# A change to a kernel

A Trainium2 kernel in raw Bass for eight cores. Each change is traced through the code before it is run; then its result is given, and at the end why.

## The inputs

From the reference program:

~~~python
kernel_name = 'mk_decoder_preln_d1_seqx_r8_8889a7'
~~~

The reference program's inputs, by name, type and shape, before any split over the cores:

~~~text
x: float32 [8, 256, 256]
ctx_2048: float32 [8, 1601, 256]
L0_attn_Wq: float32 [256, 2048]
L0_attn_Wk: float32 [256, 512]
L0_attn_Wv: float32 [256, 512]
L0_attn_Wo: float32 [2048, 256]
L0_xattn_q_w: float32 [256, 256]
L0_xattn_q_b: float32 [256]
L0_xattn_k_w: float32 [256, 256]
L0_xattn_k_b: float32 [256]
L0_xattn_v_w: float32 [256, 256]
L0_xattn_v_b: float32 [256]
L0_xattn_k_img_w: float32 [256, 256]
L0_xattn_k_img_b: float32 [256]
L0_xattn_v_img_w: float32 [256, 256]
L0_xattn_v_img_b: float32 [256]
L0_xattn_o_w: float32 [256, 256]
L0_xattn_o_b: float32 [256]
L0_xattn_norm_q_w: float32 [256]
L0_xattn_norm_k_w: float32 [256]
L0_xattn_norm_k_img_w: float32 [256]
L0_ffn_Wr: float32 [256, 8]
L0_ffn_Wg: float32 [8, 256, 256]
L0_ffn_Wu: float32 [8, 256, 256]
L0_ffn_Wd: float32 [8, 256, 256]
~~~

## The kernel

This version passes the check below. Parts that the changes do not touch are left out, as marked.

~~~python
import concourse.bass as bass
from concourse import mybir
from contextlib import ExitStack
F32 = mybir.dt.float32
BF16 = mybir.dt.bfloat16
F32R = mybir.dt.float32r
I32 = mybir.dt.int32
ALU = mybir.AluOpType
ACT = mybir.ActivationFunctionType
X_AXIS = mybir.AxisListType.X
P = 128
CORES, S, D = 8, 256, 256
NT = S // P
FT = D // P
LN_EPS, RMS_EPS = 1e-5, 1e-6
HQ, HKV, HD, WIN = 16, 4, 128, 64
NBLK = S // WIN
NSTEP = NBLK * 2
P_RING = 4
NH, XD = 16, 16
N_TXT, N_IMG = 1344, 257
NKEY = N_TXT + N_IMG
KT_TILES = -(-NKEY // P)
LAST = NKEY - (KT_TILES - 1) * P
MIX = N_TXT // P
HALF = N_TXT - MIX * P
NG = 4
HH = NH // 2
PHASES = [(0, 0), (1, 0), (0, 1), (1, 1)]
NPH = len(PHASES)
XSTEP = NPH * KT_TILES
PARTS = [(0, 0), (1, 0), (2, 0), (0, 1), (1, 1), (0, 2), (1, 2)]
QSLOT = [(0, 3), (3, 5), (5, 7)]
NPART = len(PARTS)
KROWS = XD * NPART
XROWS = KROWS + 2
MAXN = N_TXT // 3
MAX_CHUNKS = [(0, MAXN), (MAXN, MAXN), (2 * MAXN, MAXN), (N_TXT, N_IMG)]
NCHK = len(MAX_CHUNKS)
NO_SCORE = -3e38
XP_RING = 3
KW_RING = 3
CHUNKS = [(0, 2), (2, 4), (4, 6), (6, 8), (8, 10), (10, 11), (11, 13)]
NCH = len(CHUNKS)
NORM_BATCHES = [(0, 6), (6, 13)]
VW = XD + 1
E, F = 8, 256
W_RING = 4
W_RAW = 2
NEWTON = 3
def kinds_of(t):
    return [(0, 0, P)] if t < MIX else [(0, 0, HALF), (1, HALF, P)] if t == MIX else [(1, 0, key_count(t))]
def chunk_of(t):
    return next((j, t - t0) for j, (t0, t1) in enumerate(CHUNKS) if t0 <= t < t1)
def v_slots(t):
    return (t,) if t < MIX else (MIX, MIX + 1) if t == MIX else (t + 1,)
def key_count(t):
    return LAST if t == KT_TILES - 1 else P
def chunk_keys(j):
    return CHUNKS[j][0] * P, min(CHUNKS[j][1] * P, NKEY)
def key_kinds(j):
    k0, k1 = chunk_keys(j)
    return [(w, max(k0, a), min(k1, b)) for w, a, b in ((0, 0, N_TXT), (1, N_TXT, NKEY)) if max(k0, a) < min(k1, b)]
COPIED = [(0, 2, 3, 5, 6), (3,), (3,), (3,)]
COPIES = [(ph, h) for ph in range(NPH) for h in COPIED[ph]]
def maxima(ph):
    out, behind = [], []
    for h in range(HH):
        units = [("mx", ph, h, c) for c in range(NCHK)]
        out += units[:2] + behind + units[2:]
        behind = [("hm", ph, h)] if h in COPIED[ph] else []
    return out + behind
FRONT = [(("ak", 0), 0), (("ak", 1), 1), (("aq", 0), 1), (("aq", 1), 1), (("ak", 2), 1), (("ak", 3), 2), (("vt", 0), 1), (("vt", 1), 0),
         (("aq", 2), 1), (("aq", 3), 2), (("aq", 4), 1), (("kind",), 0), (("aq", 5), 1), (("aq", 6), 0), (("aq", 7), 0)]
class Context:
    def __init__(self):
        self.made, self.squared = 0, 0
        self.after = [(6, g) for g in ([("kr", 0)], [], [("sc", 0)], [("kt", 0), ("sc", 1), ("ks", 0)],
                                       [("kp", 0), ("kt", 1), ("sc", 2), ("ks", 1)], [("kp", 1), ("kt", 2), ("ks", 2)])]
        self.after += [(13, g) for g in ([("kr", 1), ("kp", 2)], [], [("sc", 3)], [("kt", 3), ("sc", 4)],
                                         [("ks", 3), ("kt", 4), ("sc", 5)], [("ks", 4), ("kt", 5), ("kp", 3), ("sc", 6)],
                                         [("ks", 5), ("kt", 6), ("kp", 4)], [("ks", 6), ("kp", 5)],
                                         [("kp", 6), ("krow", 0), ("kd", 0), ("kd", 1)])]
    def product(self):
        t = self.made
        self.made += 1
        j, i = chunk_of(t)
        last = t + 1 == CHUNKS[j][1]
        return [("kk", t)] + self.squares(t) + ([("ct", j + 2)] if last and j + 2 < NCH else [])
    def squares(self, until):
        out = [("sq", t) for t in range(self.squared, until)]
        self.squared = until
        return out
    def next(self):
        if not self.after or self.after[0][0] > self.made:
            return []
        need, group = self.after.pop(0)
        return (self.squares(need) if self.squared < need else []) + group
def schedule():
    context = Context()
    ev = [("ln",), ("ct", 0)] + context.product() + [("xt",), ("ct", 1)]
    for e, keys in FRONT:
        for _ in range(keys):
            ev += context.product()
        ev += [e] + context.next()
    early = maxima(0)
    values = [("vv", t) for t in range(KT_TILES)]
    def some(n):
        return [early.pop(0) for _ in range(min(n, len(early)))]
    behind = {3: [("o", 0, 0), ("o", 0, 1)], 4: [("o", 0, 2), ("o", 0, 3), ("x1", 0)], 5: [("xa", 0), ("xT", 0)], 6: [("q", 0), ("qsq", 0)],
# ... lines 111 to 123 left out
    ev += [("o", 1, 0), ("o", 1, 1), ("v", NSTEP - 1), ("qx", 0, 0), ("qx", 0, 1)]
    ev += [("o", 1, 2), ("qx", 0, 2), ("qx", 0, 3)] + some(8) + [("o", 1, 3)] + some(4) + [("x1", 1)]
    ev += some(5) + [("xa", 1)] + some(2) + [("xT", 1)] + some(2) + [("q", 1), ("qsq", 1)]
    ev += some(len(early)) + [("mred", 0), ("mpost", 0), ("qr", 1), ("wd", 0), ("wd", 1), ("wrd",), ("xb", 0), ("xb", 1), ("vb",)]
    mid = {s: [] for s in range(XSTEP)}
    end = {s: [] for s in range(XSTEP + 1)}
    for ph in range(1, NPH):
        s0, s1 = max(0, KT_TILES * (ph - 1) - 3), KT_TILES * ph - 3
        units = maxima(ph)
        for i, e in enumerate(units):
            at, part = divmod(i * (s1 - s0) * 3 // len(units), 3)
            (mid if part == 0 else end)[s0 + at].append(e)
        end[s1 - 1] += [("mred", ph)]
        end[s1] += [("mpost", ph)]
    for at, steps in ((2, [("qx", 1, 0), ("qx", 1, 1)]), (4, [("qx", 1, 2), ("qx", 1, 3)])):
        end[at] += steps
    for ph in range(NPH - 1):
        mid[KT_TILES * (ph + 1) + 2] += [("otr", ph)]
    for at, steps in ((30, [("atr", 0)]), (32, [("oproj", 0)]), (33, [("ln3", 0)]), (35, [("cT", 0)])):
        end[at] += steps
    for e, at in ((0, 14), (1, 24), (2, 32), (3, 40)):
        end[at] += [("ws", e), ("wd", e + W_RAW)]
    end[45] += [("wr",)]
# ... lines 147 to 150 left out
        if s and s % KT_TILES == 0:
            ev += [("oev", s // KT_TILES - 1)]
        ev += end[s]
    ev += [("pv", XSTEP - 1), ("oev", NPH - 1), ("otr", NPH - 1), ("atr", 1), ("oproj", 1), ("ln3", 1), ("cT", 1)]
    for e in range(E + 1):
        if e < E:
            ev += [("gu", e)]
# ... lines 158 to 166 left out
                ev += [("wd", e - 1 + W_RING + W_RAW)]
    return ev
SCHEDULE = schedule()
MISC1 = dict.fromkeys(("ct", "kk", "kt", "xT", "q", "qx", "mx", "mpost"), (6, 7))
MISC3 = dict.fromkeys(("mx", "mpost", "xT", "q", "qx", "otr", "atr", "oproj", "cT"), (4, 5, 7))
BANKS = [MISC1 | dict.fromkeys(("xt", "ak", "aq", "vt", "v", "vv"), (4, 5)) | {"s": (0, 1), "t": (2, 3)},
         MISC1 | {"v": (4,), "vv": (4,), "o": (5,), "s": (0, 1), "t": (2, 3), "mx": (0, 1, 2, 3)},
         MISC3 | {"st": (0, 2), "gu": (0, 2), "router": (7,), "dn": (4, 5)}]
O_BANK = 6
def bank_uses():
    used, turn, place, stretch, before = [0] * 8, {}, {}, 0, None
# ... lines 178 to 190 left out
PLACE, USED_BEFORE = bank_uses()
def decoder_layer(nc, a, out):
    ctx = ExitStack()
    with ctx:
        def sb(name, shape, dt=F32, stack=ctx):
            return stack.enter_context(nc.sbuf_tensor(name, shape, dt))
        def sem(name):
            return ctx.enter_context(nc.semaphore(name))
        X = sb("X", [P, NT, D])
        ident = sb("ident", [P, P])
# ... lines 201 to 212 left out
        Vc = sb("Vc", [P, KT_TILES + 1, NH, VW])
        ks01_wq = sb("ks01_wq", [P, 4 * NKEY])
        ks23_made = sb("ks23_made", [P, 4 * NKEY])
        KS = [m[:, :].bitcast(BF16).rearrange("p (g h n) -> p g h n", g=2, h=4) for m in (ks01_wq, ks23_made)]
# ... lines 217 to 219 left out
        QS = sb("QS", [P, NG, 4, S], BF16)
# ... lines 221 to 226 left out
        qparts = sb("qparts", [P, NT, NH, NPART, XD], BF16)
        sumsq_q = sb("sumsq_q", [P, NT])
        q_rstd = sb("q_rstd", [P, NT])
        xmax = sb("xmax", [P, NPH, HH, NCHK])
        mtop = sb("mtop", [P, 2, HH])
        mneg = sb("mneg", [P, 2 * HH])
        mT = sb("mT", [2 * HH, P], BF16)
        junk = sb("junk", [P, D])
        with ExitStack() as sa:
            XT = sb("XT", [P, FT, S], stack=sa)
# ... lines 237 to 242 left out
            XN = made[:, at[4] + 2 * D:at[4] + 2 * D + NT * D].rearrange("p (t n) -> p t n", t=NT)
# ... lines 244 to 248 left out
            VT = wv_vt[:, FT * HKV * HD:].rearrange("p (h n) -> p h n", h=HKV)
            kw = wv_vt[:, 0:KW_RING * FT * 2 * P].rearrange("p (r f n) -> p r f n", r=KW_RING, f=FT)
            wo = sb("wo", [P, HQ, D], stack=sa)
            QT = sb("QT", [P, NBLK, HQ, WIN], stack=sa)
            KT = sb("KT", [P, HKV, S], stack=sa)
            V = sb("V", [P, 3, HKV * HD], stack=sa)
            PA = sb("PA", [P, P_RING, 512], stack=sa)
            PT = sb("PT", [P, 2, 512], stack=sa)
            wk = PA[:, 0:2, :].rearrange("p r n -> p (r n)").rearrange("p (f n) -> p f n", f=FT)
            maskf = PT[:, 0, 0:3 * P].rearrange("p (m n) -> p m n", m=3)
            OT = sb("OT", [P, HQ, S], stack=sa)
# ... lines 260 to 269 left out
        with ExitStack() as sc:
            attnT = sb("attnT", [P, FT, S], stack=sc)
            XN3 = sb("XN3", [P, NT, D], stack=sc)
# ... lines 273 to 276 left out
            PX = sb("PX", [P, XP_RING, 2, 512], stack=sc)
            Osb = sb("Osb", [P, 2, S], stack=sc)
            copied = sb("copied", [P, 2, NCHK - 1, MAXN], BF16, stack=sc)
            attn = sb("attn", [P, NT, D], stack=sc)
            oinv = sb("oinv", [P, 2, 2, 4], stack=sc)
            otmp = sb("otmp", [P, 2, 2, 64], stack=sc)
# ... lines 283 to 295 left out
        psum = ctx.enter_context(nc.psum_tensor("psum", [P, 8, 512], F32))
# ... lines 297 to 312 left out
        kind_cast, kind_rows = sem("kind_cast"), [sem(f"kind_rows{i}") for i in range(2)]
# ... lines 314 to 321 left out
        copied_part, copied_max = sem("copied_part"), sem("copied_max")
        mneg_ready, m_rows = sem("mneg_ready"), sem("m_rows")
        pv_done, o_evac, attn_part = sem("pv_done"), sem("o_evac"), sem("attn_part")
# ... lines 325 to 327 left out
        c_xn, c_xhi, c_shift, c_exp = sem("c_xn"), sem("c_xhi"), sem("c_shift"), sem("c_exp")
# ... lines 329 to 331 left out
        def wait_full(eng, *e):
            b, n = PLACE[e]
            eng.wait_ge(bank_full[b], n + 1)
        def wait_read(eng, *e):
            b, n = PLACE[e]
            eng.wait_ge(bank_free[b], n + 1)
        def wait_all_read(eng, steps):
            last = {}
            for e in steps:
                b, n = PLACE[e]
                last[b] = max(last.get(b, 0), n + 1)
            for b, n in sorted(last.items()):
                eng.wait_ge(bank_free[b], n)
        def link_on(eng, semaphore):
            count = [0]
            def link(ins):
                count[0] += 1
                ins.then_inc(semaphore, 1)
                eng.wait_ge(semaphore, count[0])
            return link
        @block.sync
        def _(sp):
            def load_heads(w, n, h0, h1, done):
                sp.dma_start(w[:, :, h0 * HD:h1 * HD],
                             a[n][:, h0 * HD:h1 * HD].rearrange("(f p) n -> p f n", p=P)).then_inc(done, 16)
            def wt(name):
                return a[name].rearrange("(f p) n -> p f n", p=P)
            c_ = a["ctx"]
            def load_text(t0, t1, done):
                sp.dma_start(ctxk[:, t0:t1, :], c_[N_IMG + t0 * P:N_IMG + t1 * P, :].rearrange("(t p) d -> p t d", p=P)).then_inc(done, 16)
# ... lines 362 to 364 left out
            def load_keys(i, s):
                sp.dma_start(xk_w[i], wt(f"wT_k{s}")).then_inc(load_xk[i], 16)
                sp.dma_start(xk_b[i], a[f"L0_xattn_k{s}_b"].partition_broadcast(P)).then_inc(load_xk_b[i], 16)
# ... lines 368 to 397 left out
            for e in SCHEDULE:
                kind_, arg = e[0], e[1:]
                if kind_ == "krow":
# ... lines 401 to 406 left out
                    else:
                        wait_read(sp, "xt")
                        wait_all_read(sp, [("kk", t) for t in range(KT_TILES)])
                        wait_all_read(sp, [("vv", t) for t in range(KT_TILES)])
                    sp.dma_start(KS[half][KROWS:XROWS, :, :, :].rearrange("p g h n -> p (g h) n"),
                                 kind[:, :].unsqueeze(1).to_broadcast([2, NH // 2, NKEY])).then_inc(kind_rows[half], 16)
                elif kind_ == "kd":
                    g = arg[0]
                    half, r = divmod(g, 2)
                    for i, (pk, _) in enumerate(PARTS):
                        sp.dma_start(KS[half][XD * i:XD * (i + 1), r, :, :], kp[64 * r:64 * r + 64, pk, half, :]).then_inc(ks_loaded[g], 16)
                elif kind_ == "mpost":
                    wait_read(sp, *e)
                    half, qt = PHASES[arg[0]]
                    sp.dma_start(QS[KROWS:XROWS, 2 * half:2 * half + 2, :, qt * P:(qt + 1) * P].rearrange("p g h n -> p (g h) n"),
                                 mT[:, :]).then_inc(m_rows, 16)
                elif kind_ == "wrd":
                    sp.dma_start(wr[:, :, :], a["L0_ffn_Wr"].rearrange("(f p) n -> p f n", p=P)).then_inc(load_r, 16)
                    sp.dma_start(tri[:, :, :], a["c_tri"]).then_inc(load_r, 16)
# ... lines 426 to 439 left out
        def _(pe):
            def product(dst, stationary, moving, first, last):
                for k, (s_, m_) in enumerate(((0, 0), (0, 1), (1, 0))):
                    mm = pe.matmul(dst, stationary(s_), moving(m_), start=first and k == 0, stop=last and k == 2)
                return mm
            def project(dst, w, head):
                for f in range(FT):
                    mm = pe.matmul(dst, w[:, f, head * HD:(head + 1) * HD], XT[:, f, :], start=(f == 0), stop=(f == FT - 1))
                return mm
            pe.wait_ge(load_ident, 16)
            OBv = bank[O_BANK].rearrange("p (k q) -> p k q", k=2)
            for e in SCHEDULE:
# ... lines 452 to 578 left out
                                       identb[:, :], start=True, stop=True)
                    mm.then_inc(done, 1)
                elif kind_ == "mx":
                    ph, h, c = arg
                    half, qt = PHASES[ph]
                    g = 2 * half + h // 4
                    if (h % 4, c) == (0, 0):
                        pe.wait_ge(ks_loaded[g], 16 * NPART)
                        wait_read(pe, "qx", qt, g)
                    k0, kn = MAX_CHUNKS[c]
                    pe.matmul(dst[:, 0:kn], QS[0:KROWS, g, h % 4, qt * P:(qt + 1) * P], KS[half][0:KROWS, h // 4, h % 4, k0:k0 + kn],
                              start=True, stop=True).then_inc(done, 1)
                elif kind_ == "mpost":
                    pe.wait_ge(mneg_ready, arg[0] + 1)
                    pe.transpose(dst[0:2 * HH, 0:P], mneg[:, :], ident[:, :]).then_inc(done, 1)
                elif kind_ == "st":
                    s = arg[0]
                    ph, t = divmod(s, KT_TILES)
                    half, qt = PHASES[ph]
                    kn = key_count(t)
                    if s < 2:
                        pe.wait_ge(bank_free[b + 1], USED_BEFORE[b + 1])
                    if s == 0 or s == KT_TILES:
                        pe.wait_ge(kind_rows[half], 16)
                    if t == 0:
                        pe.wait_ge(m_rows, 16 * (ph + 1))
                    for h in range(HH):
                        mm = pe.matmul(psum[0:kn, b + h // 4, (h % 4) * P:(h % 4 + 1) * P], KS[half][0:XROWS, h // 4, h % 4, t * P:t * P + kn],
                                       QS[0:XROWS, 2 * half + h // 4, h % 4, qt * P:(qt + 1) * P], start=True, stop=True)
                    mm.then_inc(done, 1)
                elif kind_ == "pv":
                    s = arg[0]
                    ph, t = divmod(s, KT_TILES)
                    half = PHASES[ph][0]
                    kn = key_count(t)
                    if s == 0:
                        pe.wait_ge(bank_free[O_BANK], USED_BEFORE[O_BANK])
                        wait_all_read(pe, [("vv", k) for k in range(KT_TILES)])
                    if t == 0 and ph:
                        pe.wait_ge(o_evac, ph)
                    wait_read(pe, "st", s)
                    for v in v_slots(t):
                        for h in range(HH):
                            gg, r = divmod(h, 4)
                            mm = pe.matmul(OBv[32 * r:32 * r + VW, v // (MIX + 1), gg * P:(gg + 1) * P], Vc[0:kn, v, HH * half + h, :],
                                           PX[0:kn, s % XP_RING, gg, r * P:(r + 1) * P],
                                           start=(v == 0 and gg == 0), stop=(v == KT_TILES and gg == 1), skip_group_check=True,
                                           tile_position=(0, 32 * r))
                    mm.then_inc(pv_done, 1)
                elif kind_ == "otr":
                    pe.wait_ge(o_evac, arg[0] + 1)
                    for kd in range(2):
                        for gg in range(2):
                            o = (2 * kd + gg) * P
                            mm = pe.transpose(dst[:, o:o + P], Osb[:, kd, gg * P:(gg + 1) * P], ident[:, :])
                    mm.then_inc(done, 1)
                elif kind_ == "atr":
                    u = arg[0]
                    pe.wait_ge(attn_part, 2 * (u + 1))
                    for f in range(FT):
                        mm = pe.transpose(dst[:, f * P:(f + 1) * P], attn[:, u, f * P:(f + 1) * P], ident[:, :])
                    mm.then_inc(done, 1)
                elif kind_ == "oproj":
                    u = arg[0]
                    pe.wait_ge(load_xo, 32)
                    wait_read(pe, "atr", u)
                    for f in range(FT):
                        mm = pe.matmul(dst[:, 0:D], attnT[:, f, u * P:(u + 1) * P], xo_w[:, f, :], start=(f == 0), stop=(f == FT - 1))
                    mm.then_inc(done, 1)
                elif kind_ == "cT":
                    u = arg[0]
                    pe.wait_ge(c_xn, u + 1)
                    for f in range(FT):
                        mm = pe.transpose(dst[:, f * P:(f + 1) * P], XN3[:, u, f * P:(f + 1) * P], ident[:, :])
                    mm.then_inc(done, 1)
# ... lines 654 to 660 left out
                elif kind_ == "gu":
                    ex = arg[0]
                    if ex == 0:
                        wait_all_read(pe, [("cT", u) for u in range(NT)])
                    pe.wait_ge(w_lo, ex + 1)
                    for j in range(2):
# ... lines 667 to 680 left out
        def _(act):
            act.wait_ge(sums_cleared, 2)
            for e in SCHEDULE:
# ... lines 684 to 752 left out
                elif kind_ == "xT":
                    u = arg[0]
                    wait_full(act, *e)
                    act.activation(xT[:, :, u * P:(u + 1) * P], src[:, 0:D].rearrange("p (f n) -> p f n", f=FT), ACT.Copy).then_inc(done, 1)
                elif kind_ == "qsq":
                    u = arg[0]
                    wait_read(act, "q", u)
                    if u == 0:
                        act.wait_ge(sq_done, KT_TILES)
                    else:
                        act.wait_ge(qsq_done, u)
                    act.activation(junk[:, :], qraw[:, u, :], ACT.Square, accum_out=sumsq_q[:, u:u + 1]).then_inc(qsq_done, 1)
                elif kind_ == "qr":
                    u = arg[0]
                    for i, (s0, s1) in enumerate(QSLOT):
                        act.wait_ge(q_parts, 3 * u + i + 1)
                        act.activation(qparts[:, u, :, s0 + 1:s1, :],
                                       qparts[:, u, :, s0:s0 + 1, :].to_broadcast([P, NH, s1 - s0 - 1, XD]), ACT.Copy).then_inc(q_copied, 1)
                elif kind_ == "qx":
                    u, g = arg
                    wait_full(act, *e)
                    act.activation(QS[0:KROWS, g, :, u * P:(u + 1) * P], src[0:KROWS, :].rearrange("p (h n) -> p h n", h=4),
                                   ACT.Copy).then_inc(done, 1)
                elif kind_ == "mx" and arg[:2] in COPIES and arg[2] < NCHK - 1:
                    i = COPIES.index(arg[:2])
                    wait_full(act, *e)
                    if i >= 2:
                        act.wait_ge(copied_max, i - 1)
                    act.activation(copied[:, i % 2, arg[2], :], src[:, 0:MAXN], ACT.Copy).then_inc(done, 1)
                elif kind_ == "st":
                    s = arg[0]
                    kn = key_count(s % KT_TILES)
                    wait_full(act, *e)
                    if s >= XP_RING:
                        act.wait_ge(pv_done, s - XP_RING + 1)
                    act.activation(PX[0:kn, s % XP_RING, :, :], psum[0:kn, b:b + 2, :], ACT.Exp, scale=float(XD) ** -0.5).then_inc(done, 1)
                elif kind_ == "oev":
                    g = arg[0]
                    act.wait_ge(pv_done, KT_TILES * (g + 1))
                    if g:
                        wait_full(act, "otr", g - 1)
                    act.activation(Osb[:, :, :], bank[O_BANK].rearrange("p (k q) -> p k q", k=2), ACT.Copy).then_inc(o_evac, 1)
                elif kind_ == "atr":
                    wait_full(act, *e)
                    act.wait_ge(v_bias_summed, 1)
                    for f in range(FT):
                        ins = act.activation(attnT[:, f, arg[0] * P:(arg[0] + 1) * P], src[:, f * P:(f + 1) * P], ACT.Identity,
                                             bias=v_bias_sum[:, f:f + 1])
                    ins.then_inc(done, 1)
                elif kind_ == "wr":
                    act.wait_ge(load_r, 32)
# ... lines 804 to 826 left out
        def _(dve):
# ... lines 828 to 845 left out
            def layer_norm(tiles, dst):
                t0, t1 = tiles[0], tiles[-1] + 1
                for t in tiles:
                    ins = dve.bn_stats(stats[:, t, :], X[:, t, :])
                link(ins)
                for t in tiles:
                    ins = dve.bn_aggr(meanvar[:, t, :], stats[:, t, :])
                link(ins)
                inverse_root(meanvar[:, t0:t1, 1], 1.0, LN_EPS, len(tiles), rstd[:, t0:t1])
                for t in tiles:
                    ins = dve.tensor_scalar(dst[:, t, :], X[:, t, :], meanvar[:, t, 0:1], rstd[:, t:t + 1], ALU.subtract, ALU.mult)
                return ins
# ... lines 858 to 860 left out
            for e in SCHEDULE:
# ... lines 862 to 940 left out
                elif kind_ == "q":
                    u = arg[0]
                    wait_full(dve, *e)
                    dve.tensor_tensor(qraw[:, u, :], src[:, 0:D], xq_b[:, :], ALU.add).then_inc(done, 1)
                elif kind_ == "qr":
                    u = arg[0]
# ... lines 947 to 956 left out
                    dve.wait_ge(q_parts, 3 * u + 2)
                    dve.tensor_tensor(part[2], res, part[1], ALU.subtract).then_inc(q_parts, 1)
                elif kind_ == "mx":
                    ph, h, c = arg
                    if (ph, h) in COPIES and c < NCHK - 1:
                        continue
                    wait_full(dve, *e)
                    dve.tensor_reduce(xmax[:, ph, h, c:c + 1], src[:, 0:MAX_CHUNKS[c][1]], X_AXIS, ALU.max).then_inc(done, 1)
                elif kind_ == "hm":
                    wait_all_read(dve, [("mx",) + arg + (c,) for c in range(NCHK - 1)])
                    text = copied[:, COPIES.index(arg) % 2, :, :].rearrange("p c n -> p (c n)")
                    dve.tensor_scalar(text, text, NO_SCORE, NO_SCORE, ALU.max, ALU.max, accum_out=xmax[:, arg[0], arg[1], 0:1]).then_inc(copied_max, 1)
                elif kind_ == "mred":
                    ph = arg[0]
                    copies = sum(p <= ph for p, _ in COPIES)
                    dve.wait_ge(copied_max, copies)
                    wait_all_read(dve, [u for u in maxima(ph) if u[0] == "mx"])
                    dve.tensor_reduce(mtop[:, 0, :], xmax[:, ph, :, 0:NCHK - 1], X_AXIS, ALU.max)
                    link(dve.tensor_copy(mtop[:, 1, :], xmax[:, ph, :, NCHK - 1]))
                    dve.tensor_scalar(mneg[:, :], mtop[:, :, :].rearrange("p k h -> p (k h)"), -1.0, None, ALU.mult).then_inc(mneg_ready, 1)
                elif kind_ == "mpost":
                    ph = arg[0]
                    wait_full(dve, *e)
                    if ph:
                        dve.wait_ge(m_rows, 16 * ph)
                    dve.tensor_copy(mT[:, :], src[0:2 * HH, 0:P]).then_inc(done, 1)
                elif kind_ == "otr":
                    half, qt = PHASES[arg[0]]
                    wait_full(dve, *e)
                    ov = src.rearrange("p (k g h d) -> p k g h d", k=2, g=2, h=4)
                    link(dve.reciprocal(oinv[:, :, :, :], ov[:, :, :, :, XD]))
                    for kd in range(2):
                        ins = dve.tensor_tensor(otmp[:, kd, :, :].rearrange("p g (h d) -> p g h d", h=4), ov[:, kd, :, :, 0:XD],
                                                oinv[:, kd, :, :].unsqueeze(3).to_broadcast([P, 2, 4, XD]), ALU.mult)
                    ins.then_inc(done, 1)
                    wait_read(dve, *e)
                    dve.tensor_tensor(attn[:, qt, P * half:P * (half + 1)], otmp[:, 0, :, :].rearrange("p g n -> p (g n)"),
                                      otmp[:, 1, :, :].rearrange("p g n -> p (g n)"), ALU.add).then_inc(attn_part, 1)
                elif kind_ == "oproj":
                    u = arg[0]
                    wait_full(dve, *e)
                    dve.wait_ge(x_biased, u + 1)
                    dve.tensor_tensor(X[:, u, :], X[:, u, :], src[:, 0:D], ALU.add).then_inc(done, 1)
                elif kind_ == "ln3":
                    wait_read(dve, "oproj", arg[0])
                    layer_norm([arg[0]], XN3).then_inc(c_xn, 1)
                elif kind_ == "cT":
                    u = arg[0]
                    dve.wait_ge(c_xhi, u + 1)
                    dve.tensor_tensor(XT3[:, 1, :, u * P:(u + 1) * P], src[:, 0:D].rearrange("p (f n) -> p f n", f=FT),
                                      XT3[:, 0, :, u * P:(u + 1) * P].bitcast(F32), ALU.subtract).then_inc(done, 1)
                elif kind_ == "router":
                    wait_full(dve, *e)
                    lv = src[:, 0:NT * E].rearrange("p (t e) -> p t e", e=E)
                    link(dve.tensor_reduce(top[:, :], lv, X_AXIS, ALU.max))
                    dve.tensor_tensor(logit[:, :, :], lv, top[:, :].unsqueeze(2).to_broadcast([P, NT, E]), ALU.subtract).then_inc(c_shift, 1)
                elif kind_ == "gates":
                    dve.wait_ge(c_exp, 1)
# ... lines 1015 to 1050 left out
            def inverse_root(src, scale, eps, y):
                n = y.shape[1]
                v, t = (k[:, 0:n] for k in pool_newton)
                link(pool.tensor_scalar(v, src, scale, eps, ALU.mult, ALU.add))
                link(pool.tensor_tensor(y, v, minus_half[:, 0:n], ALU.pow))
                link(pool.tensor_tensor(t, y, y, ALU.mult))
                link(pool.tensor_tensor(t, t, v, ALU.mult))
                link(pool.tensor_scalar(t, t, -0.5, 1.5, ALU.mult, ALU.add))
                return pool.tensor_tensor(y, y, t, ALU.mult)
# ... lines 1060 to 1109 left out
def kernel(**inputs):
# ... lines 1111 to 1113 left out
    def constants():
        r = _np.arange(P)[:, None] % WIN
        k = _np.arange(P)[None, :]
        own = (k < WIN) & (k <= r)
        std = (k >= r + 1) & (k <= r + WIN)
        swap = ((k < WIN) & (k <= r)) | ((k >= WIN) & (k - WIN >= r + 1))
        mask = _np.stack([_np.where(m, 0.0, -1e30) for m in (own, std, swap)], 1).astype(_np.float32)
        tri = _np.broadcast_to(_np.tril(_np.ones((E, E), _np.float32), -1), (P, E, E))
        kinds = _np.zeros((2, NKEY), _np.float32)
        kinds[0, :N_TXT] = 1.0
        kinds[1, N_TXT:] = 1.0
        return {"c_ident": _np.eye(P, dtype=_np.float32), "c_mask": mask, "c_tri": _np.ascontiguousarray(tri), "c_kind": kinds}
# ... lines 1126 to 1139 left out
    aps = {n[3:]: nc.dram_tensor(n, v.shape, mybir.dt.from_np(v.dtype), kind="ExternalInput").ap() for n, v in in_maps[0].items()}
    out = nc.dram_tensor("out_x", (S, D), F32, kind="ExternalOutput").ap()
# ... lines 1142 to 1145 left out
~~~

## The check

Each version is built for the chip and then run in the instruction-level simulator with its race detector on. The run must end, and the outputs must be finite and agree with the reference within bounds. A version can fail by a data race, a semaphore race, a deadlock, NaN or inf, wrong values, a read of memory that it has not written, or a refusal by the build. The simulator fills memory that was never written with NaN and refuses most reads of bytes that still belong to an earlier tile. The race detector takes semaphore waits and drains, with what follows from them, as order. Queue order serves between TensorE's matmuls and transposes, except in the row-tile case below; on another engine it does not order a compute instruction's write after an earlier compute instruction's read, whatever the distance. It also counts as data races, when nothing orders them, two engines on one PSUM bank and 32-partition quadrant, reads included; two matmuls from different row tiles of one tiling mode into one bank and quadrant; and two Pool instructions in which different Q7 cores both read or both write the same 16 partitions, the cores being counted from each operand's start partition. A wait on an engine's compute instruction covers its earlier compute instructions. Most reads of SBUF or PSUM bytes last written under another tensor's name are refused, padding included.

## Change 1, to the kernel above

~~~diff
--- before.py
+++ after.py
@@ -25,9 +25,8 @@
 MIX = N_TXT // P
 HALF = N_TXT - MIX * P
 NG = 4
-HH = NH // 2
-PHASES = [(0, 0), (1, 0), (0, 1), (1, 1)]
-NPH = len(PHASES)
+GH = NH // NG
+NPH = NG
 XSTEP = NPH * KT_TILES
 PARTS = [(0, 0), (1, 0), (2, 0), (0, 1), (1, 1), (0, 2), (1, 2)]
 QSLOT = [(0, 3), (3, 5), (5, 7)]
@@ -61,14 +60,13 @@
 def key_kinds(j):
     k0, k1 = chunk_keys(j)
     return [(w, max(k0, a), min(k1, b)) for w, a, b in ((0, 0, N_TXT), (1, N_TXT, NKEY)) if max(k0, a) < min(k1, b)]
-COPIED = [(0, 2, 3, 5, 6), (3,), (3,), (3,)]
-COPIES = [(ph, h) for ph in range(NPH) for h in COPIED[ph]]
-def maxima(ph):
+COPIED = {(0, 0): (0, 2), (1, 0): (0, 2), (0, 1): (0, 2), (2, 0): (3,), (3, 0): (3,)}
+def maxima(g, u):
     out, behind = [], []
-    for h in range(HH):
-        units = [("mx", ph, h, c) for c in range(NCHK)]
+    for h in range(GH):
+        units = [("mx", g, u, h, c) for c in range(NCHK)]
         out += units[:2] + behind + units[2:]
-        behind = [("hm", ph, h)] if h in COPIED[ph] else []
+        behind = [("hm", g, u, h)] if h in COPIED.get((g, u), ()) else []
     return out + behind
 FRONT = [(("ak", 0), 0), (("ak", 1), 1), (("aq", 0), 1), (("aq", 1), 1), (("ak", 2), 1), (("ak", 3), 2), (("vt", 0), 1), (("vt", 1), 0),
          (("aq", 2), 1), (("aq", 3), 2), (("aq", 4), 1), (("kind",), 0), (("aq", 5), 1), (("aq", 6), 0), (("aq", 7), 0)]
@@ -103,7 +101,7 @@
         for _ in range(keys):
             ev += context.product()
         ev += [e] + context.next()
-    early = maxima(0)
+    early = maxima(0, 0) + maxima(1, 0)
     values = [("vv", t) for t in range(KT_TILES)]
     def some(n):
         return [early.pop(0) for _ in range(min(n, len(early)))]
@@ -124,23 +122,21 @@
     ev += [("o", 1, 0), ("o", 1, 1), ("v", NSTEP - 1), ("qx", 0, 0), ("qx", 0, 1)]
     ev += [("o", 1, 2), ("qx", 0, 2), ("qx", 0, 3)] + some(8) + [("o", 1, 3)] + some(4) + [("x1", 1)]
     ev += some(5) + [("xa", 1)] + some(2) + [("xT", 1)] + some(2) + [("q", 1), ("qsq", 1)]
-    ev += some(len(early)) + [("mred", 0), ("mpost", 0), ("qr", 1), ("wd", 0), ("wd", 1), ("wrd",), ("xb", 0), ("xb", 1), ("vb",)]
+    ev += some(6) + [("qr", 1)] + some(4) + [("qx", 1, 0)] + maxima(0, 1)
+    ev += [("mred", 0), ("mpost", 0), ("qx", 1, 1), ("wd", 0), ("wd", 1), ("wrd",), ("xb", 0), ("xb", 1), ("vb",)]
     mid = {s: [] for s in range(XSTEP)}
     end = {s: [] for s in range(XSTEP + 1)}
     for ph in range(1, NPH):
         s0, s1 = max(0, KT_TILES * (ph - 1) - 3), KT_TILES * ph - 3
-        units = maxima(ph)
+        units = early + maxima(1, 1) if ph == 1 else maxima(ph, 0) + maxima(ph, 1)
         for i, e in enumerate(units):
             at, part = divmod(i * (s1 - s0) * 3 // len(units), 3)
             (mid if part == 0 else end)[s0 + at].append(e)
         end[s1 - 1] += [("mred", ph)]
         end[s1] += [("mpost", ph)]
-    for at, steps in ((2, [("qx", 1, 0), ("qx", 1, 1)]), (4, [("qx", 1, 2), ("qx", 1, 3)])):
-        end[at] += steps
+    end[2] += [("qx", 1, 2), ("qx", 1, 3)]
     for ph in range(NPH - 1):
         mid[KT_TILES * (ph + 1) + 2] += [("otr", ph)]
-    for at, steps in ((30, [("atr", 0)]), (32, [("oproj", 0)]), (33, [("ln3", 0)]), (35, [("cT", 0)])):
-        end[at] += steps
     for e, at in ((0, 14), (1, 24), (2, 32), (3, 40)):
         end[at] += [("ws", e), ("wd", e + W_RAW)]
     end[45] += [("wr",)]
@@ -151,7 +147,8 @@
         if s and s % KT_TILES == 0:
             ev += [("oev", s // KT_TILES - 1)]
         ev += end[s]
-    ev += [("pv", XSTEP - 1), ("oev", NPH - 1), ("otr", NPH - 1), ("atr", 1), ("oproj", 1), ("ln3", 1), ("cT", 1)]
+    ev += [("pv", XSTEP - 1), ("oev", NPH - 1), ("otr", NPH - 1), ("atr", 0), ("atr", 1), ("oproj", 0), ("oproj", 1), ("ln3",),
+           ("cT", 0), ("cT", 1)]
     for e in range(E + 1):
         if e < E:
             ev += [("gu", e)]
@@ -167,6 +164,7 @@
                 ev += [("wd", e - 1 + W_RING + W_RAW)]
     return ev
 SCHEDULE = schedule()
+COPIES = [e[1:] for e in SCHEDULE if e[0] == "hm"]
 MISC1 = dict.fromkeys(("ct", "kk", "kt", "xT", "q", "qx", "mx", "mpost"), (6, 7))
 MISC3 = dict.fromkeys(("mx", "mpost", "xT", "q", "qx", "otr", "atr", "oproj", "cT"), (4, 5, 7))
 BANKS = [MISC1 | dict.fromkeys(("xt", "ak", "aq", "vt", "v", "vv"), (4, 5)) | {"s": (0, 1), "t": (2, 3)},
@@ -227,10 +225,10 @@
         qparts = sb("qparts", [P, NT, NH, NPART, XD], BF16)
         sumsq_q = sb("sumsq_q", [P, NT])
         q_rstd = sb("q_rstd", [P, NT])
-        xmax = sb("xmax", [P, NPH, HH, NCHK])
-        mtop = sb("mtop", [P, 2, HH])
-        mneg = sb("mneg", [P, 2 * HH])
-        mT = sb("mT", [2 * HH, P], BF16)
+        xmax = sb("xmax", [P, NPH, GH, NT, NCHK])
+        mtop = sb("mtop", [P, 2, GH, NT])
+        mneg = sb("mneg", [P, 2 * GH * NT])
+        mT = sb("mT", [2 * GH * NT, P], BF16)
         junk = sb("junk", [P, D])
         with ExitStack() as sa:
             XT = sb("XT", [P, FT, S], stack=sa)
@@ -417,9 +415,7 @@
                         sp.dma_start(KS[half][XD * i:XD * (i + 1), r, :, :], kp[64 * r:64 * r + 64, pk, half, :]).then_inc(ks_loaded[g], 16)
                 elif kind_ == "mpost":
                     wait_read(sp, *e)
-                    half, qt = PHASES[arg[0]]
-                    sp.dma_start(QS[KROWS:XROWS, 2 * half:2 * half + 2, :, qt * P:(qt + 1) * P].rearrange("p g h n -> p (g h) n"),
-                                 mT[:, :]).then_inc(m_rows, 16)
+                    sp.dma_start(QS[KROWS:XROWS, arg[0], :, :], mT[:, :]).then_inc(m_rows, 16)
                 elif kind_ == "wrd":
                     sp.dma_start(wr[:, :, :], a["L0_ffn_Wr"].rearrange("(f p) n -> p f n", p=P)).then_inc(load_r, 16)
                     sp.dma_start(tri[:, :, :], a["c_tri"]).then_inc(load_r, 16)
@@ -579,62 +575,58 @@
                                        identb[:, :], start=True, stop=True)
                     mm.then_inc(done, 1)
                 elif kind_ == "mx":
-                    ph, h, c = arg
-                    half, qt = PHASES[ph]
-                    g = 2 * half + h // 4
-                    if (h % 4, c) == (0, 0):
+                    g, u, h, c = arg
+                    if (h, c) == (0, 0):
                         pe.wait_ge(ks_loaded[g], 16 * NPART)
-                        wait_read(pe, "qx", qt, g)
+                        wait_read(pe, "qx", u, g)
                     k0, kn = MAX_CHUNKS[c]
-                    pe.matmul(dst[:, 0:kn], QS[0:KROWS, g, h % 4, qt * P:(qt + 1) * P], KS[half][0:KROWS, h // 4, h % 4, k0:k0 + kn],
+                    pe.matmul(dst[:, 0:kn], QS[0:KROWS, g, h, u * P:(u + 1) * P], KS[g // 2][0:KROWS, g % 2, h, k0:k0 + kn],
                               start=True, stop=True).then_inc(done, 1)
                 elif kind_ == "mpost":
                     pe.wait_ge(mneg_ready, arg[0] + 1)
-                    pe.transpose(dst[0:2 * HH, 0:P], mneg[:, :], ident[:, :]).then_inc(done, 1)
+                    pe.transpose(dst[0:2 * GH * NT, 0:P], mneg[:, :], ident[:, :]).then_inc(done, 1)
                 elif kind_ == "st":
                     s = arg[0]
-                    ph, t = divmod(s, KT_TILES)
-                    half, qt = PHASES[ph]
+                    g, t = divmod(s, KT_TILES)
                     kn = key_count(t)
                     if s < 2:
                         pe.wait_ge(bank_free[b + 1], USED_BEFORE[b + 1])
-                    if s == 0 or s == KT_TILES:
-                        pe.wait_ge(kind_rows[half], 16)
+                    if t == 0 and g % 2 == 0:
+                        pe.wait_ge(kind_rows[g // 2], 16)
                     if t == 0:
-                        pe.wait_ge(m_rows, 16 * (ph + 1))
-                    for h in range(HH):
-                        mm = pe.matmul(psum[0:kn, b + h // 4, (h % 4) * P:(h % 4 + 1) * P], KS[half][0:XROWS, h // 4, h % 4, t * P:t * P + kn],
-                                       QS[0:XROWS, 2 * half + h // 4, h % 4, qt * P:(qt + 1) * P], start=True, stop=True)
+                        pe.wait_ge(m_rows, 16 * (g + 1))
+                    for h in range(GH):
+                        mm = pe.matmul(psum[0:kn, b + h // 2, (h % 2) * S:(h % 2 + 1) * S], KS[g // 2][0:XROWS, g % 2, h, t * P:t * P + kn],
+                                       QS[0:XROWS, g, h, :], start=True, stop=True)
                     mm.then_inc(done, 1)
                 elif kind_ == "pv":
                     s = arg[0]
-                    ph, t = divmod(s, KT_TILES)
-                    half = PHASES[ph][0]
+                    g, t = divmod(s, KT_TILES)
                     kn = key_count(t)
                     if s == 0:
                         pe.wait_ge(bank_free[O_BANK], USED_BEFORE[O_BANK])
                         wait_all_read(pe, [("vv", k) for k in range(KT_TILES)])
-                    if t == 0 and ph:
-                        pe.wait_ge(o_evac, ph)
+                    if t == 0 and g:
+                        pe.wait_ge(o_evac, g)
                     wait_read(pe, "st", s)
                     for v in v_slots(t):
-                        for h in range(HH):
-                            gg, r = divmod(h, 4)
-                            mm = pe.matmul(OBv[32 * r:32 * r + VW, v // (MIX + 1), gg * P:(gg + 1) * P], Vc[0:kn, v, HH * half + h, :],
-                                           PX[0:kn, s % XP_RING, gg, r * P:(r + 1) * P],
-                                           start=(v == 0 and gg == 0), stop=(v == KT_TILES and gg == 1), skip_group_check=True,
-                                           tile_position=(0, 32 * r))
+                        for h in range(GH):
+                            mm = pe.matmul(OBv[32 * h:32 * h + VW, v // (MIX + 1), :], Vc[0:kn, v, GH * g + h, :],
+                                           PX[0:kn, s % XP_RING, h // 2, (h % 2) * S:(h % 2 + 1) * S],
+                                           start=(v == 0), stop=(v == KT_TILES), skip_group_check=True,
+                                           tile_position=(0, 32 * h))
                     mm.then_inc(pv_done, 1)
                 elif kind_ == "otr":
                     pe.wait_ge(o_evac, arg[0] + 1)
                     for kd in range(2):
-                        for gg in range(2):
-                            o = (2 * kd + gg) * P
-                            mm = pe.transpose(dst[:, o:o + P], Osb[:, kd, gg * P:(gg + 1) * P], ident[:, :])
+                        for u in range(NT):
+                            o = (2 * kd + u) * P
+                            mm = pe.transpose(dst[:, o:o + P], Osb[:, kd, u * P:(u + 1) * P], ident[:, :])
                     mm.then_inc(done, 1)
                 elif kind_ == "atr":
                     u = arg[0]
-                    pe.wait_ge(attn_part, 2 * (u + 1))
+                    if u == 0:
+                        pe.wait_ge(attn_part, NG)
                     for f in range(FT):
                         mm = pe.transpose(dst[:, f * P:(f + 1) * P], attn[:, u, f * P:(f + 1) * P], ident[:, :])
                     mm.then_inc(done, 1)
@@ -647,7 +639,7 @@
                     mm.then_inc(done, 1)
                 elif kind_ == "cT":
                     u = arg[0]
-                    pe.wait_ge(c_xn, u + 1)
+                    pe.wait_ge(c_xn, 1)
                     for f in range(FT):
                         mm = pe.transpose(dst[:, f * P:(f + 1) * P], XN3[:, u, f * P:(f + 1) * P], ident[:, :])
                     mm.then_inc(done, 1)
@@ -773,12 +765,12 @@
                     wait_full(act, *e)
                     act.activation(QS[0:KROWS, g, :, u * P:(u + 1) * P], src[0:KROWS, :].rearrange("p (h n) -> p h n", h=4),
                                    ACT.Copy).then_inc(done, 1)
-                elif kind_ == "mx" and arg[:2] in COPIES and arg[2] < NCHK - 1:
-                    i = COPIES.index(arg[:2])
+                elif kind_ == "mx" and arg[:3] in COPIES and arg[3] < NCHK - 1:
+                    i = COPIES.index(arg[:3])
                     wait_full(act, *e)
                     if i >= 2:
                         act.wait_ge(copied_max, i - 1)
-                    act.activation(copied[:, i % 2, arg[2], :], src[:, 0:MAXN], ACT.Copy).then_inc(done, 1)
+                    act.activation(copied[:, i % 2, arg[3], :], src[:, 0:MAXN], ACT.Copy).then_inc(done, 1)
                 elif kind_ == "st":
                     s = arg[0]
                     kn = key_count(s % KT_TILES)
@@ -957,49 +949,50 @@
                     dve.wait_ge(q_parts, 3 * u + 2)
                     dve.tensor_tensor(part[2], res, part[1], ALU.subtract).then_inc(q_parts, 1)
                 elif kind_ == "mx":
-                    ph, h, c = arg
-                    if (ph, h) in COPIES and c < NCHK - 1:
+                    g, u, h, c = arg
+                    if (g, u, h) in COPIES and c < NCHK - 1:
                         continue
                     wait_full(dve, *e)
-                    dve.tensor_reduce(xmax[:, ph, h, c:c + 1], src[:, 0:MAX_CHUNKS[c][1]], X_AXIS, ALU.max).then_inc(done, 1)
+                    dve.tensor_reduce(xmax[:, g, h, u, c:c + 1], src[:, 0:MAX_CHUNKS[c][1]], X_AXIS, ALU.max).then_inc(done, 1)
                 elif kind_ == "hm":
                     wait_all_read(dve, [("mx",) + arg + (c,) for c in range(NCHK - 1)])
                     text = copied[:, COPIES.index(arg) % 2, :, :].rearrange("p c n -> p (c n)")
-                    dve.tensor_scalar(text, text, NO_SCORE, NO_SCORE, ALU.max, ALU.max, accum_out=xmax[:, arg[0], arg[1], 0:1]).then_inc(copied_max, 1)
+                    dve.tensor_scalar(text, text, NO_SCORE, NO_SCORE, ALU.max, ALU.max, accum_out=xmax[:, arg[0], arg[2], arg[1], 0:1]).then_inc(copied_max, 1)
                 elif kind_ == "mred":
-                    ph = arg[0]
-                    copies = sum(p <= ph for p, _ in COPIES)
-                    dve.wait_ge(copied_max, copies)
-                    wait_all_read(dve, [u for u in maxima(ph) if u[0] == "mx"])
-                    dve.tensor_reduce(mtop[:, 0, :], xmax[:, ph, :, 0:NCHK - 1], X_AXIS, ALU.max)
-                    link(dve.tensor_copy(mtop[:, 1, :], xmax[:, ph, :, NCHK - 1]))
-                    dve.tensor_scalar(mneg[:, :], mtop[:, :, :].rearrange("p k h -> p (k h)"), -1.0, None, ALU.mult).then_inc(mneg_ready, 1)
+                    g = arg[0]
+                    copies = [i + 1 for i, c in enumerate(COPIES) if c[0] == g]
+                    if copies:
+                        dve.wait_ge(copied_max, copies[-1])
+                    wait_all_read(dve, [e for u in range(NT) for e in maxima(g, u) if e[0] == "mx"])
+                    dve.tensor_reduce(mtop[:, 0, :, :], xmax[:, g, :, :, 0:NCHK - 1], X_AXIS, ALU.max)
+                    link(dve.tensor_copy(mtop[:, 1, :, :], xmax[:, g, :, :, NCHK - 1]))
+                    dve.tensor_scalar(mneg[:, :], mtop[:, :, :, :].rearrange("p k h u -> p (k h u)"), -1.0, None, ALU.mult).then_inc(mneg_ready, 1)
                 elif kind_ == "mpost":
                     ph = arg[0]
                     wait_full(dve, *e)
                     if ph:
                         dve.wait_ge(m_rows, 16 * ph)
-                    dve.tensor_copy(mT[:, :], src[0:2 * HH, 0:P]).then_inc(done, 1)
+                    dve.tensor_copy(mT[:, :], src[0:2 * GH * NT, 0:P]).then_inc(done, 1)
                 elif kind_ == "otr":
-                    half, qt = PHASES[arg[0]]
                     wait_full(dve, *e)
-                    ov = src.rearrange("p (k g h d) -> p k g h d", k=2, g=2, h=4)
+                    ov = src.rearrange("p (k u h d) -> p k u h d", k=2, u=NT, h=GH)
                     link(dve.reciprocal(oinv[:, :, :, :], ov[:, :, :, :, XD]))
                     for kd in range(2):
-                        ins = dve.tensor_tensor(otmp[:, kd, :, :].rearrange("p g (h d) -> p g h d", h=4), ov[:, kd, :, :, 0:XD],
-                                                oinv[:, kd, :, :].unsqueeze(3).to_broadcast([P, 2, 4, XD]), ALU.mult)
+                        ins = dve.tensor_tensor(otmp[:, kd, :, :].rearrange("p u (h d) -> p u h d", h=GH), ov[:, kd, :, :, 0:XD],
+                                                oinv[:, kd, :, :].unsqueeze(3).to_broadcast([P, NT, GH, XD]), ALU.mult)
                     ins.then_inc(done, 1)
                     wait_read(dve, *e)
-                    dve.tensor_tensor(attn[:, qt, P * half:P * (half + 1)], otmp[:, 0, :, :].rearrange("p g n -> p (g n)"),
-                                      otmp[:, 1, :, :].rearrange("p g n -> p (g n)"), ALU.add).then_inc(attn_part, 1)
+                    dve.tensor_tensor(attn[:, :, GH * XD * arg[0]:GH * XD * (arg[0] + 1)], otmp[:, 0, :, :], otmp[:, 1, :, :],
+                                      ALU.add).then_inc(attn_part, 1)
                 elif kind_ == "oproj":
                     u = arg[0]
                     wait_full(dve, *e)
                     dve.wait_ge(x_biased, u + 1)
                     dve.tensor_tensor(X[:, u, :], X[:, u, :], src[:, 0:D], ALU.add).then_inc(done, 1)
                 elif kind_ == "ln3":
-                    wait_read(dve, "oproj", arg[0])
-                    layer_norm([arg[0]], XN3).then_inc(c_xn, 1)
+                    for u in range(NT):
+                        wait_read(dve, "oproj", u)
+                    layer_norm([0, 1], XN3).then_inc(c_xn, 1)
                 elif kind_ == "cT":
                     u = arg[0]
                     dve.wait_ge(c_xhi, u + 1)
~~~

### Trace

1. Hunks in the diff's order.
 - Constants: `HH` and `PHASES` go. `GH = 4`, `NPH = NG = 4`, and `XSTEP` stays 52.
 - `COPIED` is keyed by (g, u). `maxima(g, u)` gives 16 mx steps plus one hm per copied head.
 - `early` is now `maxima(0, 0) + maxima(1, 0)`.
 - Schedule: `some(6)`, `qr 1`, `some(4)`, `qx 1 0`, `maxima(0, 1)`, then `mred 0`. What is left of `early` goes into phase 1. The atr/oproj/ln3/cT steps move to the end.
 - `COPIES` becomes the order of hm in `SCHEDULE`.
 - `xmax`, `mtop`, `mneg` and `mT` are reshaped with equal sizes.
 - SP: the m-row DMA writes `QS[KROWS:XROWS, g, :, :]`.
 - PE: mx, mpost, st, pv, otr, atr and cT are reindexed.
 - ACT: mx reads `arg[:3]`.
 - DVE: mx, hm, mred, mpost, otr, ln3.

2. Scores and exp. st writes `psum[0:kn, b + h // 2, (h % 2) * S:...]`. For h = 0..3 this is bank b columns 0-255 and 256-511, then bank b+1 the same. Each matmul has N = 256, and K is 114 rows. The second `start=True` in a bank clears bits but not data, and nothing accumulates there. ACT exps both banks into `PX[.., 2, 512]`, and pv reads with the same h index. The layouts agree.

3. pv accumulation. `start=(v == 0)` now applies to every h, and each h writes at 32*h, its own quadrant (17 of 32 partitions). At v = 0 the start clears the whole bank on that quadrant. Slots 1..10 accumulate into columns 0-255. Slot 11 (v // 11 = 1) first touches columns 256-511, where the bits are clear, so it overwrites. Slots 12 and 13 then add. Could one head's start wipe another's sum? The Trainium skill's PSUM page makes the zero region per bank and per quadrant, so no.

4. Row maxima. mneg is ordered (k h u), 2*4*2 = 16 columns; transposed, mT is [16, 128]. The destination is (k, h, 256) with 256 = u*128 + p, so the flat order matches. The new form needs 256-wide rows paired with 128-wide ones. The earlier DMA also had unequal shapes, [2, 8, 128] against [16, 128]; whether the builder splits this one cannot be shown from the print, but the byte counts agree. mT reuse is held by `dve.wait_ge(m_rows, 16 * ph)`.

5. Reuse of mtop and mneg. mred g follows mpost g-1 on DVE, whose `wait_full` covers the transpose, which itself waited on `mneg_ready`. The old reads are therefore ordered before the new writes.

6. How far does `early` get? Each of its two lists has 16 + 2 = 18 items, so 36 in all. The order inside one list is: h0: mx0 mx1 mx2 mx3 (0-3); h1: mx0 mx1 hm(h0) mx2 mx3 (4-8); h2: mx0..mx3 (9-12); h3: mx0 mx1 hm(h2) mx2 mx3 (13-17). Lines of `schedule` are partly left out. They cannot take mx before `("qx", 0, 0)`, because PE's `wait_read(pe, "qx", u, g)` would then hang the passing version too. From that point the lines are printed: 8 + 4 + 5 + 2 + 2 = 21, then 6 makes 27, then 4 makes 31. So `some(6)` ends at item 8 of maxima(1, 0). `some(4)` takes items 9-12, which are mx(1,0,2,0..3). Five items remain, including hm(1,0,2).

7. Order of hm in the schedule. The first 18 items give (0,0,0) and (0,0,2). Item 6 of (1,0) gives (1,0,0). Then `maxima(0, 1)` gives (0,1,0) and (0,1,2). The remainder, placed by `units = early + maxima(1, 1)`, gives (1,0,2). Last come (2,0,3) and (3,0,3). COPIES indices are therefore 0:(0,0,0), 1:(0,0,2), 2:(1,0,0), 3:(0,1,0), 4:(0,1,2), 5:(1,0,2).

8. Does the ring guard assume that copies are issued in the same order as their hm? ACT does `i = COPIES.index(arg[:3])`, then `if i >= 2: act.wait_ge(copied_max, i - 1)`.
 - First trips: (0,0,0) and (0,0,2) have i = 0 and 1 and do not wait.
 - (1,0,0) has i = 2 and waits for 1, which hm(0,0,0), earlier, supplies.
 - (1,0,2) has i = 5 and waits for 4. It is reached in `some(4)`, before `maxima(0, 1)`.

9. Who can bring `copied_max` to 4? Only the hm branch increments it, and DVE runs hm in schedule order. The fourth is hm(0,1,0), which does `wait_all_read(dve, [("mx",) + arg + (c,) ...])` for mx(0,1,0,0..2). Those reads are the ACT copies of mx(0,1,0,c), with i = 3, which stand after mx(1,0,2,0) in ACT's own stream. ACT is blocked at that wait with the count at most 3. The cycle is ACT at mx(1,0,2,0), then copied_max 4, then hm(0,1,0), then ACT mx(0,1,0,*). No schedule escapes it.

10. Could another branch take mx(1,0,2,0) off ACT? (1,0,2) is in COPIES, since `COPIED[(1, 0)] = (0, 2)`, and c = 0 < 3, so DVE takes `continue` and ACT copies. The cycle stands. DVE would already stop at mx(1,0,2,3) or shortly after, and PE behind unfreed banks.

11. Remaining places. In mred, `copies[-1]` is 5 for g = 0, which lies behind the same block. otr's tensor_tensor reads one PSUM input, `ov`; `otmp[:, 0, :, :]` is [P, 2, 64] against the attn slice [P, 2, 64]. atr waits `attn_part` 4, met by four otr steps. ln3 increments `c_xn` once, and cT waits for 1. mpost's source rows 0:16 match mT. None of these fails earlier.

12. Weighing. The cycle in step 9 is certain and is met before the first `mred`. The DMA shape in step 4 is only a possible refusal, and it moves matching flat data. The forecast is a deadlock with ACT waiting on `copied_max` for 4.

Verdict before the run: it deadlocks (chance of passing: 3 in 100).

### Result

The version deadlocked.

~~~text
DeadlockException: Deadlock detected!
simulate(): machine quiescent with 21 timeline(s) still parked — deadlock:
  core 0 I-132: parked on SemWait { wait: SyncWait { sync_type: semaphore, id: 115, ant_name: Some("bank_free7"), wait_mode: sem_ge_imm, wait_value: Some(18), wait_reg: None }, receive_overhead_ns: 0 }
  core 0 I-2180: parked on SemWait { wait: SyncWait { sync_type: semaphore, id: 172, ant_name: Some("copied_max"), wait_mode: sem_ge_imm, wait_value: Some(4), wait_reg: None }, receive_overhead_ns: 8 }
  core 0 I-2751: parked on SemWait { wait: SyncWait { sync_type: semaphore, id: 103, ant_name: Some("bank_full3"), wait_mode: sem_ge_imm, wait_value: Some(12), wait_reg: None }, receive_overhead_ns: 7 }
  core 0 I-3263: parked on SemWait { wait: SyncWait { sync_type: semaphore, id: 178, ant_name: Some("load_w0"), wait_mode: sem_ge_imm, wait_value: Some(48), wait_reg: None }, receive_overhead_ns: 35 }
[cut]
~~~

## Trying a fix

Step 9 found it: `copied_max` waiting for 4 is ACT's `i - 1` at mx(1,0,2,0), i = 5. The message is cut. A repair must put hm(1,0,2) before `maxima(0, 1)`; `some(7)` does so and keeps the set of copied heads.

~~~diff
--- before.py
+++ after.py
@@ -123,5 +123,5 @@
     ev += [("o", 1, 2), ("qx", 0, 2), ("qx", 0, 3)] + some(8) + [("o", 1, 3)] + some(4) + [("x1", 1)]
     ev += some(5) + [("xa", 1)] + some(2) + [("xT", 1)] + some(2) + [("q", 1), ("qsq", 1)]
-    ev += some(6) + [("qr", 1)] + some(4) + [("qx", 1, 0)] + maxima(0, 1)
+    ev += some(6) + [("qr", 1)] + some(7) + [("qx", 1, 0)] + maxima(0, 1)
     ev += [("mred", 0), ("mpost", 0), ("qx", 1, 1), ("wd", 0), ("wd", 1), ("wrd",), ("xb", 0), ("xb", 1), ("vb",)]
     mid = {s: [] for s in range(XSTEP)}
~~~

`some(7)` reaches item 15, hm(1,0,2), so (1,0,2) gets index 3 and waits for 2. Copies (0,1,0) and (0,1,2) become 4 and 5 and wait for 3 and 4, all supplied by earlier hm steps. `mred 0` waits for 6. Places are recomputed from the schedule. The risk left is a fault hidden behind the deadlock, such as an `xmax` fill in left-out lines that no longer fits its five dimensions. Chance of passing: 80 in 100.

The patched version passed the check.

The run confirms that the deadlock is gone; the patched version was not run on a chip. The patch cures this case and keeps every copied head, moving two mx steps and one hm ahead of `("qx", 1, 0)`. "A repair must put hm(1,0,2) before `maxima(0, 1)`" is too strong: hm(1,0,2) need only stand before hm(0,1,0), inside `maxima(0, 1)` if need be, to get index 3. Numbering `COPIES` by first mx would break the cycle but not repair the ring: (0,1,2) would be number 5 and wait for 4, which hm(0,1,0) supplies, while its slot still holds (1,0,2), whose hm comes sixth. The `xmax` risk guessed at left-out lines.

## Why change 1 failed

A ring guard that waits for the consumer of two numbers back needs every fill numbered two or more lower to be issued earlier, since the consumers it counts need those fills. Here fill 5, mx(1,0,2,0), stood before fill 3, that of (0,1,0), on ACT. `COPIES` is numbered by hm, while ACT fills in mx order. Before the change each phase's `maxima` was issued whole and in phase order, so the two orders agreed. The code decides it: no other printed instruction increments `copied_max`, so a chip would hang too (not run).

The trace in hindsight. The forecast was right. Steps 6 to 9 decided it, and they hold on recounting. Step 6 could not read the left-out lines of `schedule` and argued that none takes an mx before `("qx", 0, 0)`; the parked value 4 fits that. Step 10's guess about where DVE and PE stop is not pinned by the message, whose printed part names only `bank_full3` and `bank_free7` among the bank waits. Step 4's doubt about the m-row DMA's shapes is settled: the failing version was built and simulated, and the patched version keeps that DMA and passes.

To carry over. When a ring's slot numbers come from the order of the consuming steps, list both the fill order and the consume order wherever a list is cut or interleaved; a fill that stands earlier than its number says can wait for a consumer that needs later fills of the same engine.
